# A change to a kernel

A Trainium2 kernel in raw Bass. Each change is traced through the code before it is run; then its result is given, and at the end why.

## The inputs

The reference program's inputs, by name, type and shape:

~~~text
L0_attn_x: float32 [1, 4096, 256]
L0_attn_Wq: float32 [256, 256]
L0_attn_bq: float32 [256]
L0_attn_Wk: float32 [256, 256]
L0_attn_bk: float32 [256]
L0_attn_Wv: float32 [256, 256]
L0_attn_bv: float32 [256]
L0_attn_Wo: float32 [256, 256]
L0_attn_bo: float32 [256]
L0_attn_dp_w1: float32 [256, 128]
L0_attn_dp_b1: float32 [128]
L0_attn_ln_g: float32 [128]
L0_attn_ln_b: float32 [128]
L0_attn_dp_w2: float32 [128, 1]
L0_attn_dp_b2: float32 [1]
L0_attn_g_w1: float32 [1, 16]
L0_attn_g_b1: float32 [16]
L0_attn_g_w2: float32 [16, 1]
L0_attn_g_b2: float32 [1]
L0_ffn_w_shared_in: float32 [256, 512]
L0_ffn_w_shared_out: float32 [256, 256]
L0_ffn_w1_shared: float32 [256, 512]
L0_ffn_w2: float32 [8, 256, 256]
L0_ffn_w_gate: float32 [256, 8]
L0_ffn_gate_bias: float32 [8]
L0_c: float32 [1, 256]
L0_wmod: float32 [256, 1536]
L1_attn_Wq: float32 [256, 256]
L1_attn_Wk: float32 [256, 256]
L1_attn_Wv: float32 [256, 256]
L1_attn_Wb: float32 [256, 4]
L1_attn_Wgamma: float32 [256, 4]
L1_attn_rot_logit: float32 [4]
L1_attn_conv_q: float32 [256, 4]
L1_attn_conv_k: float32 [256, 4]
L1_attn_conv_v: float32 [256, 4]
L1_attn_o_norm_w: float32 [64]
L1_attn_Wo: float32 [256, 256]
L1_attn_frac_conv_w: float32 [4, 256, 2]
L1_attn_frac_gate_w: float32 [256, 1]
L1_attn_frac_gate_b: float32 [1]
L1_attn_mixer_norm_w: float32 [256]
L1_ffn_weight_q: int8 [256, 256]
L1_ffn_weight_scale: float32 [256]
L1_ffn_bias: float32 [256]
L1_c: float32 [1, 256]
L1_wmod: float32 [256, 1536]
~~~

## The kernel

This version passes the check below. Parts that the changes do not touch are left out, as marked.

~~~python
import concourse.bass as bass
from concourse import mybir
from contextlib import ExitStack
F32 = mybir.dt.float32
BF16 = mybir.dt.bfloat16
ACT = mybir.ActivationFunctionType
ALU = mybir.AluOpType
AX = mybir.AxisListType
P = 128
S, E = 4096, 256
T = S // P
G = S // 512
J = 4
EH = E // P
# ... lines 15 to 19 left out
class Steps:
    def __init__(self, *names, back=1):
        self.primed = back * len(names)
        self.at = {n: i + 1 for i, n in enumerate(names)}
        self.n = len(names)
    def __call__(self, turn, name):
        return turn * self.n + self.primed + self.at[name]
# ... lines 27 to 42 left out
    k["ident"] = sb("ident", [P, P], F32)
# ... lines 44 to 114 left out
def project(nc, k, d, sem, x_res, v17, HD, qk_dram):
    FV = Steps("stats", "aggr", "rstd", "xn")
    FA = Steps("std", "hT")
    FM = Steps("tp")
    V = Steps("r1_0", "r1_1", "r1_2", "r1_3", "v", "haggr", "hrstd", "hn")
    A = Steps("hi_0", "mid_0", "hi_1", "mid_1", "hi_2", "mid_2", "hi_3", "mid_3", "hstd")
    M = Steps("qk_0", "qk_1", "qk_2", "qk_3", "vh_0", "vh_1", "vh_2", "vh_3")
    with ExitStack() as st:
        def sb(n, s, t=F32):
            return st.enter_context(nc.sbuf_tensor(f"project_{n}", s, t))
# ... lines 125 to 132 left out
        xn = sb("xn", [P, J, E])
        hT = sb("hT", [P, EH, 512])
# ... lines 135 to 137 left out
        tp = ps("tp", [P, EH, 512]); qkp = ps("qkp", [P, 2, 512]); vhp = ps("vhp", [P, 4, 512])
# ... lines 139 to 367 left out
def attention(nc, k, d, sem, v17, qk_dram, ot_dram, gate=None, later_loads=None):
# ... lines 369 to 382 left out
    def halves(n, half):
        ca, ka, wa = block_of(n, 2 * half)
        cb, kb, wb = block_of(n, 2 * half + 1)
# ... lines 386 to 405 left out
    with ExitStack() as st:
        def sb(n, s, t=F32):
            return st.enter_context(nc.sbuf_tensor(f"attn_{n}", s, t))
# ... lines 409 to 533 left out
        def _(dve):
# ... lines 535 to 551 left out
            def stream(h, r):
                for e in range(NM):
                    count, slot = entry_count(h, e), (r + e) % 3
# ... lines 555 to 567 left out
        def _(pe):
# ... lines 569 to 584 left out
                nc.tensor.transpose(MS[slot][0:T, 0:P], nm[:], k["ident"][:]).then_inc(max_scores, 1)
            def entry(h, b, r, e):
                slot = (r + e) % 3
# ... lines 588 to 666 left out
NEXP = 8
# ... lines 668 to 687 left out
def layer0_out(nc, k, d, sem, x_res, ot_dram, weights, later_loads=None):
    FV = Steps("rl_0", "rl_1", "att", "x1", "stats", "aggr", "rstd", "xn", back=0)
    FA = Steps("std", "hT", back=0)
# ... lines 691 to 693 left out
    A = Steps("exp", "sg_0", "sg_1", "sg_2", "sg_3")
    M = Steps("lg", "ab_0", "ab_1", "ab_2", "ab_3",
              *[n for j in range(J) for n in (f"sh_{j}", *[f"ex_{j}_{e}" for e in range(NEXP // 2)])])
    with ExitStack() as st:
        def sb(n, s, t=F32):
            return st.enter_context(nc.sbuf_tensor(f"l0out_{n}", s, t))
# ... lines 700 to 705 left out
        xn = sb("xn", [P, J, E]); hT = sb("hT", [P, EH, 512])
# ... lines 707 to 710 left out
        tp = ps("tp", [P, EH, 512]); ring = ps("ring", [P, 4, 512]); shp = ps("shp", [P, 512]); lgp = ps("lgp", [P, 512])
# ... lines 712 to 738 left out
        def _(act):
            act.wait_ge(eps_set, 1)
            def front(g):
# ... lines 742 to 765 left out
        def _(dve):
# ... lines 767 to 784 left out
            def residual(g):
# ... lines 786 to 791 left out
                dve.wait_ge(fvd, FV(g, "x1"))
# ... lines 793 to 796 left out
                dve.wait_ge(fvd, FV(g, "stats"))
# ... lines 798 to 801 left out
            def normalise(g):
                xt = x_res[:, bass.ds(g * J, J), :]
                dve.wait_ge(fad, FA(g, "std"))
                nc.vector.reciprocal(rs[:], sd[:]).then_inc(fvd, 1)
                dve.wait_ge(fvd, FV(g, "rstd"))
# ... lines 807 to 810 left out
            def route(g):
                dve.wait_ge(md, M(g, "lg"))
                lg = lgp[:, 0:J * NEXP].rearrange("p (j e) -> p j e", e=NEXP)
                nc.vector.tensor_reduce(lm[:, :, 0], lg, AX.X, ALU.max).then_inc(vd, 1)
                dve.wait_ge(vd, V(g, "lmax"))
                nc.vector.tensor_tensor(lx[:], lg, lm[:].broadcast_to([P, J, NEXP]), ALU.subtract).then_inc(vd, 1)
                dve.wait_ge(ad, A(g, "exp"))
                nc.vector.tensor_reduce(es[:, :, 0], lx[:], AX.X, ALU.add).then_inc(vd, 1)
                dve.wait_ge(vd, V(g, "esum"))
                nc.vector.reciprocal(er[:], es[:]).then_inc(vd, 1)
                dve.wait_ge(vd, V(g, "erec"))
                nc.vector.tensor_tensor(p[:], lx[:], er[:].broadcast_to([P, J, NEXP]), ALU.mult).then_inc(vd, 1)
# ... lines 823 to 828 left out
                nc.vector.tensor_tensor(eq[:], eq[:], lower[:].rearrange("p (o a) b -> p o a b", o=1)
                                        .broadcast_to([P, J, NEXP, NEXP]), ALU.mult).then_inc(vd, 1)
                dve.wait_ge(vd, V(g, "eqm"))
                nc.vector.tensor_tensor(gt[:], gt[:], eq[:], ALU.add).then_inc(vd, 1)
                dve.wait_ge(vd, V(g, "cnt"))
                nc.vector.tensor_reduce(rank[:], gt[:], AX.X, ALU.add).then_inc(vd, 1)
                dve.wait_ge(vd, V(g, "rank"))
                nc.vector.scalar_tensor_tensor(w[:], rank[:], 1.5, p[:], ALU.is_lt, ALU.mult).then_inc(vd, 1)
            def gate_hidden(g, i):
                dve.wait_ge(ad, A(g, f"sg_{i}"))
                nc.vector.tensor_tensor(sT[:, i, :], ring[:, 2 * (i % 2) + 1, :], sg[:, i % 2, :],
                                        ALU.mult).then_inc(vd, 1)
            def experts(g, j):
                xt = x_res[:, bass.ds(g * J, J), :]
                dve.wait_ge(md, M(g, f"sh_{j}"))
                nc.vector.tensor_tensor(xt[:, j, :], xt[:, j, :], (shp, lgp)[j % 2][:, 0:E],
                                        ALU.add).then_inc(vd, 1)
                for e in range(NEXP):
# ... lines 847 to 849 left out
                    nc.vector.scalar_tensor_tensor(xt[:, j, :], ring[:, e // 2, (e % 2) * E:(e % 2) * E + E],
                                                   w[:, j, e:e + 1], xt[:, j, :], ALU.mult, ALU.add).then_inc(vd, 1)
# ... lines 852 to 874 left out
        def _(pe):
            pe.wait_ge(scaled, 1)
            def project(g, first=False):
                if not first:
                    pe.wait_ge(fad, FA(g - 1, "hT"))
# ... lines 880 to 887 left out
            def turn_over(g):
                pe.wait_ge(fvd, FV(g, "xn"))
# ... lines 890 to 894 left out
            def network(g):
                pe.wait_ge(fad, FA(g, "hT"))
# ... lines 897 to 904 left out
                for i in range(4):
                    if i < 2:
                        pe.wait_ge(vd, V(g - 1, f"acc_{J - 1}_{NEXP}"))
                    else:
                        pe.wait_ge(vd, V(g, f"s_{i - 2}"))
# ... lines 910 to 948 left out
HB, DK = 4, 64
C = 32
CT = P // C
TAPS = 4
def layer1_weights(nc, d, sb, sem):
    wq = sb("front_wqkv", [P, EH, 3, E], F32); wl9 = sb("front_wl9", [P, EH, 9], F32); b9 = sb("front_b9", [1, 9], F32)
    cw = sb("front_cw", [P, 6, TAPS], F32); fw = sb("front_fw", [P, EH, 4, 2], F32); mw = sb("front_mw", [P, E], F32)
    mix = sb("front_mix", [P, HB], F32); trim = sb("front_trim", [P, C], F32)
    wl = sem("w4_loaded")
    def issue(sp):
        def w(dst, src):
            sp.dma_start(dst, src, allow_slow_non_contiguous=True).then_inc(wl, 16)
        for i, n in enumerate(("Wq", "Wk", "Wv")):
# ... lines 962 to 966 left out
        for i, n in enumerate(("conv_q", "conv_k", "conv_v")):
            w(cw[:, 2 * i:2 * i + 2, :], d[f"L1_attn_{n}"].rearrange("(h p) n -> p h n", p=P))
        for i in range(4):
            for h in range(EH):
                w(fw[:, h, i, :], d["L1_attn_frac_conv_w"][i, h * P:(h + 1) * P, :])
        w(mw[:], bcast(d["L1_attn_mixer_norm_w"], P))
        w(mix[:], bcast(d["L1_attn_rot_logit"], P))
# ... lines 974 to 989 stand in the diff
        def ps(n, s, t=F32):
            return st.enter_context(nc.psum_tensor(f"front_{n}", s, t))
        wq, wl9, b9, cw, fw, mw, mix, trim, wl = weights
        f1 = sb("f1", [P, EH]); omx = sb("omx", [P, HB])
# ... lines 994 to 1007 stand in the diff
        fx = sb("fx", [P, J, E]); junk = sb("junk", [P, E])
        tp = ps("tp", [P, EH, 512]); pr = ps("pr", [P, 2, 512]); nat = ps("nat", [P, 2, 512]); gp = ps("gp", [P, 2, 512])
        csl, xout = sem("cs_loaded"), [sem("kn_out"), sem("vk_out"), sem("a_out"), sem("qkT_out")]
# ... lines 1011 to 1017 stand in the diff
        sin_v = d["c_sin"].rearrange("(t p) f -> p t f", p=P)
        @block.sync
        def _(sp):
            for s in xout:
                sp.sem_inc(s, 16 * CT if s is xout[2] else 16)
            def load(g):
                tiles = bass.ds(g * J, J)
                sp.dma_start(cs[:, 0, :, :], cos_v[:, tiles, :]).then_inc(csl, 16)
                sp.dma_start(cs[:, 1, :, :], sin_v[:, tiles, :]).then_inc(csl, 16)
# ... lines 1027 to 1039 stand in the diff
                sp.wait_ge(bad, BA(g, f"qkT_{J - 1}"))
# ... lines 1041 to 1047 stand in the diff
            store(G - 1)
            for s in xout:
                sp.wait_ge(s, (16 * G + 16) * (CT if s is xout[2] else 1))
        @block.gpsimd
        def _(pool):
            nc.gpsimd.memset(eps[:, 0:1], LN_EPS)
            nc.gpsimd.memset(eps[:, 1:2], 1e-6)
            nc.gpsimd.memset(hT[:], 0.0)
            nc.gpsimd.memset(b9[:, 0:8], 0.0)
            nc.gpsimd.memset(pre[:], 0.0).then_inc(cleared, 1)
            pool.wait_ge(wl, NWL)
            pool.wait_ge(coef, 1)
            def heads(g):
                pool.wait_ge(aad, AA(g, "sig"))
                pool.wait_ge(bvd, BV(g - 1, "vb_3"))
                pool.wait_ge(bod, BO(g - 1, "kb"))
# ... lines 1064 to 1097 stand in the diff
                pool.sem_inc(pheld, 1)
                xt = x_res[:, bass.ds(g * J, J), :]
                nc.gpsimd.tensor_tensor(xt, xt, fx[:], ALU.add).then_inc(aod, 1)
            pool.sem_inc(bod, BO.primed)
# ... lines 1102 to 1108 left out
        def _(act):
            act.wait_ge(wl, NWL)
            nc.scalar.activation(mix[:], mix[:], ACT.Sigmoid).then_inc(mixed, 1)
            act.wait_ge(coef, 1)
            act.wait_ge(cleared, 1)
# ... lines 1114 to 1121 stand in the diff
                act.wait_ge(aad, AA(g, "halo"))
                act.wait_ge(amd, AM(g, "tp"))
                for h in range(EH):
                    last = nc.scalar.activation(hT[:, h, 8:], tp[:, h, :], ACT.Identity,
                                                bias=k["mod1"][:, h:h + 1], scale=k["mod1"][:, 2 + h:3 + h])
                last.then_inc(aad, 1)
# ... lines 1128 to 1136 stand in the diff
                act.wait_ge(bod, BO(g - 1, "bt"))
                nc.scalar.activation(lg[:], pr[:, 0, 0:J * 9].rearrange("p (j e) -> p j e", e=9), ACT.Sigmoid)
                nc.scalar.activation(gam[:, bass.ds(g * J, J), :],
                                     pr[:, 0, 0:J * 9].rearrange("p (j e) -> p j e", e=9)[:, :, 4:8],
                                     ACT.Sigmoid).then_inc(aad, 1)
            def mixer_squares(g):
                act.wait_ge(amd, AM(g, "ftp"))
                for j in range(J):
                    if j:
                        act.wait_ge(fsq, J * g + j + J)
                    nc.scalar.activation(junk[:], tp[:, j // 2, (j % 2) * E:(j % 2) * E + E], ACT.Square,
                                         accum_out=fss[:, j:j + 1]).then_inc(fsq, 1)
            def mixer_spread(g):
                act.wait_ge(fsq, J * g + 2 * J)
# ... lines 1151 to 1161 stand in the diff
                nc.scalar.activation(ssd[:], ss[:], ACT.Sqrt, bias=eps[:, 1:2]).then_inc(bad, 1)
            def take_turned(g, j):
                act.wait_ge(bmd, BM(g, f"qkT_{j}"))
                act.wait_ge(xout[3], 16 * g + 16)
                nc.scalar.activation(qkG[:, j, :], pr[:, j % 2, :], ACT.Copy).then_inc(bad, 1)
            def turn(g, front, back):
                if front:
                    spread_and_halo(g)
                if back:
                    take_heads(g - 1, 0)
                    take_heads(g - 1, 1)
                if front:
                    modulate(g)
# ... lines 1175 to 1186 stand in the diff
                        take_turned(g - 1, j)
# ... lines 1188 to 1196 stand in the diff
            turn(0, True, False)
            with act.Fori(1, G) as g:
                turn(g, True, True)
            turn(G, False, True)
        @block.vector
        def _(dve):
            dve.wait_ge(mixed, 1)
            dve.wait_ge(wl, NWL)
            nc.vector.tensor_scalar(omx[:], mix[:], -1.0, 1.0, ALU.mult, ALU.add)
            nc.vector.tensor_tensor(mw[:], mw[:], k["ga1"][:], ALU.mult)
            nc.vector.tensor_reduce(f1[:], fw[:, :, :, 1], AX.X, ALU.add).then_inc(sw2, 1)
# ... lines 1208 to 1213 stand in the diff
                    last = nc.vector.bn_stats(st6[:, j, :], xt[:, j, :])
                last.then_inc(avd, 1)
                dve.wait_ge(avd, AV(g, "stats"))
                dve.sem_inc(held, 1)
                for j in range(J):
                    last = nc.vector.bn_aggr(mv[:, j, :], st6[:, j, :])
                last.then_inc(avd, 1)
            def normalise(g):
                xt = x_res[:, bass.ds(g * J, J), :]
                dve.wait_ge(aad, AA(g, "std"))
                nc.vector.reciprocal(rs[:], sd[:]).then_inc(avd, 1)
                dve.wait_ge(avd, AV(g, "rstd"))
                for j in range(J):
# ... lines 1227 to 1256 stand in the diff
                dve.wait_ge(avd, AV(g, "frr"))
                nc.vector.tensor_tensor(frg[:], frr[:], lg[:, :, 8], ALU.mult).then_inc(avd, 1)
                dve.wait_ge(avd, AV(g, "frg"))
                dve.wait_ge(aod, AO(g - 1, "fx"))
                for j in range(J):
                    last = nc.vector.scalar_tensor_tensor(fx[:, j, :], tp[:, j // 2, (j % 2) * E:(j % 2) * E + E],
                                                          frg[:, j:j + 1], mw[:], ALU.mult, ALU.mult)
                last.then_inc(avd, 1)
            def take_values(g, j):
                if j == 0:
                    dve.wait_ge(bod, BO(g, "bt"))
                    dve.wait_ge(xout[1], 16 * g + 16)
                dve.wait_ge(bmd, BM(g, f"nat_{j}"))
                nc.vector.tensor_tensor(vk[:, j, :, 0:DK], nat[:, 1, 0:E].rearrange("p (h c) -> p h c", h=HB),
# ... lines 1271 to 1312 stand in the diff
                if back:
                    take_values(g - 1, 0)
                if front:
                    normalise(g)
# ... lines 1317 to 1335 stand in the diff
            dve.sem_inc(bvd, BV.primed)
            turn(0, True, False)
            with dve.Fori(1, G) as g:
                turn(g, True, True)
            turn(G, False, True)
        @block.tensor
# ... lines 1342 to 1347 stand in the diff
                    for j in range(J):
                        last = nc.tensor.transpose(tp[:, h, j * P:(j + 1) * P], xn[:, j, h * P:(h + 1) * P],
                                                   k["ident"][:])
                last.then_inc(amd, 1)
            def project(g):
                pe.wait_ge(aad, AA(g, "hT"))
                for m in range(6):
                    if m >= 2:
                        pe.wait_ge(aad, AA(g, f"pre_{m - 2}"))
                    for h in range(EH):
                        last = nc.tensor.matmul(pr[:, m % 2, :], wq[:, h, m // 2, (m % 2) * P:(m % 2) * P + P],
                                                hT[:, h, 8:], start=(h == 0), stop=(h == 1))
                    last.then_inc(amd, 1)
            def rates(g):
                pe.wait_ge(aad, AA(g, "pre_4"))
                for j in range(J):
                    dst = pr[:, 0, j * 9:j * 9 + 9]
                    nc.tensor.matmul(dst, k["ones"][0:1, :], b9[:], start=True, stop=False)
                    for h in range(EH):
# ... lines 1367 to 1379 stand in the diff
                    pe.wait_ge(aad, AA(g, "silu_5"))
                if j:
                    pe.wait_ge(bad, BA(g, f"X_{j - 1}"))
                    pe.wait_ge(bvd, BV(g, f"vb_{j - 1}"))
                for m in range(6):
                    last = nc.tensor.transpose(nat[:, m // 4, (m % 4) * P:(m % 4) * P + P],
                                               acc[:, 0, m, j * P:(j + 1) * P], k["ident"][:])
                last.then_inc(bmd, 1)
            def turn_rotated(g, j, last_group):
                if j == 0:
                    pe.wait_ge(bvd, BV(g, "nrm"))
                if j >= 2:
                    pe.wait_ge(bad, BA(g, f"qkT_{j - 2}"))
                elif last_group:
                    pe.wait_ge(bad, BA(g - 1, "qkT_3"))
                else:
                    pe.wait_ge(aad, AA(g + 1, "sig"))
# ... lines 1397 to 1414 stand in the diff
                    turn_heads(g - 1, 1)
                if front:
                    turn_over(g)
                if back:
                    turn_heads(g - 1, 2)
                    turn_heads(g - 1, 3)
# ... lines 1421 to 1427 stand in the diff
                        turn_rotated(g - 1, j, not front)
                        square(g - 1, j - 1)
                    square(g - 1, J - 1)
            pe.sem_inc(amd, AM.primed)
            pe.sem_inc(bmd, BM.primed)
# ... lines 1433 to 1436 left out
def solve_chunks(nc, k, d, sem, a_dram, tt_dram):
    with ExitStack() as st:
        AF = st.enter_context(nc.sbuf_tensor("AF", [P, J, C, C], F32))
        TT = st.enter_context(nc.sbuf_tensor("TT", [P, J, C, C], F32))
        tmp = [st.enter_context(nc.sbuf_tensor(f"tmp{i}", [P, J, C - 1, C - 1], F32)) for i in range(2)]
# ... lines 1442 to 1444 left out
        def _(sp):
            sp.dma_start(AF[:], a_dram.rearrange("g c j h i x -> (g c j) h i x")).then_inc(al, 16)
            sp.wait_ge(row, C - 1)
            for g in range(G):
                for c in range(CT):
                    r = CT * J * g + J * c
                    sp.dma_start(tt_dram[J * g:J * g + J, HB * c:HB * c + HB, :].rearrange("t h x -> t (h x)"),
                                 TT[r:r + J, :, :, :].rearrange("p h c i -> p (h c i)")).then_inc(out, 16)
            sp.wait_ge(out, 16 * G * CT)
        @block.gpsimd
        def _(pool):
            nc.gpsimd.memset(TT[:], 0.0).then_inc(unit, 1)
            pool.wait_ge(unit, 1)
            nc.gpsimd.memset(TT[:].rearrange("p t c i -> p t (c i)")[:, :, 0:C * C:C + 1], 1.0).then_inc(unit, 1)
        @block.vector
        def _(dve):
            dve.wait_ge(unit, 2)
            dve.wait_ge(al, 16)
            for i in range(1, C):
# ... lines 1464 to 1469 left out
                nc.vector.tensor_reduce(TT[:, :, 0:i, i], buf, AX.X, ALU.add).then_inc(row, 1)
def delta_rule(nc, k, d, sem, gam, o_all, kn_dram, vk_dram, qk_dram, tt_dram):
# ... lines 1472 to 1476 left out
    MT_ = Steps("ob", "rec_0", "rec_1", "rec_2", "rec_3", "o", back=2)
    LB = 11
    with ExitStack() as st:
        def sb(n, s, t=F32):
            return st.enter_context(nc.sbuf_tensor(f"delta_{n}", s, t))
# ... lines 1482 to 1508 left out
        def _(sp):
# ... lines 1510 to 1513 left out
            def load(t, b):
                one = bass.ds(t, 1)
                q = loaded[b]
                sp.dma_start(KN[b][:].rearrange("p h c -> p (h c)"), kn_dram[:, one, :]).then_inc(q, 16)
                sp.dma_start(VK[b][:].rearrange("p h c -> p (h c)"), vk_dram[:, one, :]).then_inc(q, 16)
                sp.dma_start(QK[b][:].rearrange("p a b c -> p (a b c)"), qk_dram[:, one, :]).then_inc(q, 16)
                for c in range(CT):
# ... lines 1521 to 1523 left out
                    sp.dma_start(TTb[b][r, :, r], tt_dram[one, HB * c:HB * c + HB, :]
                                 .rearrange("o h (x i) -> x (o h) i", i=C)).then_inc(q, 16)
# ... lines 1526 to 1552 left out
        def _(act):
# ... lines 1554 to 1556 left out
            def front_uw(t, b):
                act.wait_ge(mf, MF(t, "uw"))
                act.wait_ge(mt_, MT_(t - 2, "ob"))
                nc.scalar.activation(UW[b][:].rearrange("p h c -> p (h c)"), uwp[:], ACT.Copy).then_inc(af, 1)
# ... lines 1561 to 1573 left out
            def tail(t, b):
                act.wait_ge(mt_, MT_(t, "o"))
                act.sem_inc(aheld, 1)
                nc.scalar.activation(o_all[:, bass.ds(t, 1), :].rearrange("p o c -> p (o c)"), op[:, 0:E],
                                     ACT.Copy).then_inc(at_, 1)
# ... lines 1579 to 1590 left out
        def _(dve):
# ... lines 1592 to 1596 left out
            for par in range(2):
                nc.vector.tensor_tensor(GM[:, :, par, :, :].rearrange("p t c a -> p t c a"),
# ... lines 1599 to 1601 left out
                                        .broadcast_to([P, T, CT, 2]), ALU.mult).then_inc(gm_done, 1)
            dve.wait_ge(gm_mm, 1)
            nc.vector.tensor_copy(gall[:], rp[:, 0:T * CT * 2]).then_inc(gm_cp, 1)
# ... lines 1605 to 1607 left out
            def f_at(t, b):
                dve.wait_ge(mf, MF(t, "at"))
                dve.wait_ge(mt_, MT_(t - 2, "ob"))
                nc.vector.tensor_tensor(atm[b][:].rearrange("p (a b) c -> p b a c", b=2),
                                        atp[:, :, 0:2 * P].rearrange("p b (a c) -> p b a c", a=2),
                                        causal[:].rearrange("p (a b c) -> p a b c", a=1, b=1)
                                        .broadcast_to([P, 2, 2, P]), ALU.mult).then_inc(df, 1)
            def f_qe(t, b):
                dve.wait_ge(mf, MF(t, "qe"))
                dve.wait_ge(mt_, MT_(t - 2, "o"))
                nc.vector.tensor_tensor(QE[b][:], QK[b][:, :, 1, :], qep[:, 0:2 * P]
                                        .rearrange("p (a c) -> p a c", a=2), ALU.subtract).then_inc(df, 1)
# ... lines 1620 to 1744 left out
def layer1_back(nc, k, d, sem, x_res, o_all, out):
    V1, A1, M1 = Steps("ss", "rr", "on", "x3"), Steps("sq", "ostd", "oT"), Steps("otp", "wo")
    V2, A2, O2 = Steps("stats", "aggr", "rstd", "xn"), Steps("std"), Steps("hm", "ha")
    V3, M3, O3 = Steps("amax", "xs", "ri", "qr", "q", "qT", "y", "out"), Steps("qtp", "lin"), Steps("x3b")
    with ExitStack() as st:
        def sb(n, s, t=F32):
            return st.enter_context(nc.sbuf_tensor(f"back_{n}", s, t))
# ... lines 1752 to 1756 left out
        SQ = sb("SQ", [P, J, E]); ss = sb("ss", [P, J * HB]); osd = sb("osd", [P, J * HB]); rr = sb("rr", [P, J * HB, 1])
        on = sb("on", [P, J, E]); oT = sb("oT", [P, EH, 512])
        st6 = sb("st6", [P, J, 6]); mv = sb("mv", [P, J, 2]); sd = sb("sd", [P, J]); rs = sb("rs", [P, J])
        xn = sb("xn", [P, J, E]); h4 = sb("h4", [P, J, E])
# ... lines 1761 to 2009 left out
def build(nc, d, out):
# ... lines 2011 to 2013 left out
    vk = nc.dram_tensor("vk_beta", [P, T, 2 * E], F32, kind="Internal").ap()
# ... lines 2015 to 2018 left out
        def sb(n, s, t):
            return st.enter_context(nc.sbuf_tensor(n, s, t))
        def sem(n):
            return st.enter_context(nc.semaphore(n))
# ... lines 2023 to 2079 left out
~~~

## The check

Each version is built for the chip and then run in the instruction-level simulator with its race detector on. The run must end, and the outputs must be finite and agree with the reference within bounds. A version can fail by a data race, a semaphore race, a deadlock, NaN or inf, wrong values, a read of memory that it has not written, or a refusal by the build. The simulator fills memory that was never written with NaN and refuses most reads of bytes that still belong to an earlier tile.

## Change 1, to the kernel above

~~~diff
--- before.py
+++ after.py
@@ -974,16 +974,16 @@
         w(trim[:], d["c_trim"])
     return (wq, wl9, b9, cw, fw, mw, mix, trim, wl), issue
 def layer1_front(nc, k, d, sem, x_res, gam, kn_dram, vk_dram, a_dram, qk_dram, weights):
-    AV = Steps("stats", "aggr", "rstd", "xn", *[f"fr_{h}_{t}" for t in range(5) for h in range(2)],
-               *[f"cv_{m}_{t}" for a in (0, 2, 4) for t in range(TAPS) for m in (a, a + 1)], "frr", "frg", "frx")
-    BV = Steps(*[f"vb_{j}" for j in range(J)], "t1", "t2", "t3", "t4", "ra", "rb", "sc", "ro", "ss", "rr", "nrm",
-               *[f"A_{j}" for j in range(J)])
-    AA = Steps("std", "halo", "hT", *[f"pre_{m}" for m in range(6)], "sig", *[f"silu_{m}" for m in range(6)], "fstd")
-    BA = Steps(*[f"X_{j}" for j in range(J)], "sq", "sstd", *[f"qkT_{j}" for j in range(J)])
+    AV = Steps("stats", "aggr", "rstd", "xn",
+               *[f"cv_{m}_{t}" for a in (0, 2, 4) for t in range(TAPS - 1) for m in (a, a + 1)], "frr", "frg", "frx")
+    BV = Steps(*[f"vb_{j}" for j in range(J)], "te_0", "te_1", "to_0", "to_1", "ra", "rb", "ro", "ss", "rr", "nrm", "A")
+    AA = Steps("std", "halo", "hT", *[f"pre_{m}" for m in range(6)], "fstd", "sig", *[f"silu_{m}" for m in range(6)])
+    BA = Steps(*[f"X_{j}" for j in range(J)], "own", "sq", "sstd", *[f"qkT_{j}" for j in range(J)])
     AM = Steps("tp", *[f"pr_{m}" for m in range(6)], "lg", "ftp")
-    BM = Steps(*[f"nat_{j}" for j in range(J)], "qkT_0", *[n for j in range(1, J) for n in (f"qkT_{j}", f"G_{j - 1}")], f"G_{J - 1}")
+    BM = Steps(*[f"nat_{j}" for j in range(J)], *[f"qkT_{j}" for j in range(J)], "G")
     AO = Steps("fx")
-    BO = Steps("bt", "cm", "sm", "t1", "t2", "t3", "t4", "ra", "rb", "sc", "ro", "m2", "kb")
+    BO = Steps("bt", "cos", "sin", "cos2", "m2", "kb")
+    SHIFTS = (0, 1, 2, 4, 8)
     with ExitStack() as st:
         def sb(n, s, t=F32):
             return st.enter_context(nc.sbuf_tensor(f"front_{n}", s, t))
@@ -994,14 +994,13 @@
         st6 = sb("st6", [P, J, 6]); mv = sb("mv", [P, J, 2]); sd = sb("sd", [P, J]); rs = sb("rs", [P, J])
         eps = sb("eps", [P, 2])
         xn = sb("xn", [P, J, E]); hT = sb("hT", [P, EH, 8 + 512])
-        fr = sb("fr", [P, 2, EH, 512])
+        taps = sb("taps", [P, EH, len(SHIFTS), P])
         pre = sb("pre", [P, 6, 3 + 512]); acc = sb("acc", [P, 2, 6, 512])
         lg = sb("lg", [P, J, 9]); bt4 = sb("bt4", [P, J, HB])
-        X = sb("X", [P, J, 2, HB, DK]); XR = sb("XR", [P, J, 2, HB, DK]); SQ = sb("SQ", [P, J, 2, HB, DK])
-        cs = sb("cs", [P, 2, J, 32]); csm = sb("csm", [P, 2, J, HB, 32])
-        tq = [sb(f"tq{i}", [P, J, HB, 32]) for i in range(4)]
-        tk = [sb(f"tk{i}", [P, J, HB, 32]) for i in range(4)]
-        ss = sb("ss", [P, J, 2, HB]); ssd = sb("ssd", [P, J, 2, HB]); rr = sb("rr", [P, J, 2, HB, 1])
+        X = sb("X", [P, 2, J, HB, DK]); XR = sb("XR", [P, 2, J, HB, DK]); SQ = sb("SQ", [P, 2, J, HB, DK])
+        cs = sb("cs", [P, 2, J, 32]); csm = sb("csm", [P, 3, J, HB, 32])
+        te = sb("te", [P, 2, J * HB, 2, 32]); to = sb("to", [P, 2, J * HB, 2, 32])
+        ss = sb("ss", [P, 2, J, HB]); ssd = sb("ssd", [P, 2, J, HB]); rr = sb("rr", [P, 2, J, HB, 1])
         vk = sb("vk", [P, J, HB, 2 * DK]); m2 = sb("m2", [P, J, HB, C]); AB = sb("AB", [P, J, HB, C])
         fss = sb("fss", [P, J]); fsd = sb("fsd", [P, J]); frr = sb("frr", [P, J]); frg = sb("frg", [P, J])
         qkG = sb("qkG", [P, J, 4 * P])
@@ -1011,7 +1010,9 @@
         avd, aad, amd, aod = (sem(f"front_a_{e}") for e in ("dve", "act", "pe", "pool"))
         bvd, bad, bmd, bod = (sem(f"front_b_{e}") for e in ("dve", "act", "pe", "pool"))
         held, sheld, pheld = sem("p4_held"), sem("p4_sp_held"), sem("p4_pool_held")
+        theld = sem("p4_pe_held")
         sw2, fsq, cleared, mixed, coef = sem("w4_sum"), sem("frac_squares"), sem("cleared"), sem("mixed"), sem("coefs")
+        tap_set = sem("tap_diagonals")
         block = st.enter_context(nc.Block())
         NWL = 16 * 21
         cos_v = d["c_cos"].rearrange("(t p) f -> p t f", p=P)
@@ -1027,13 +1028,13 @@
             def store(g):
                 tiles = bass.ds(g * J, J)
                 sp.wait_ge(bvd, BV(g, "nrm"))
-                sp.dma_start(kn_dram[:, tiles, :], XR[:, :, 1, :, :].rearrange("p j h c -> p j (h c)"))\
+                sp.dma_start(kn_dram[:, tiles, :], XR[:, 1, :, :, :].rearrange("p j h c -> p j (h c)"))\
                     .then_inc(xout[0], 16)
                 sp.wait_ge(bod, BO(g, "kb"))
                 sp.sem_inc(sheld, 1)
                 sp.wait_ge(bvd, BV(g, f"vb_{J - 1}"))
                 sp.dma_start(vk_dram[:, tiles, :], vk[:].rearrange("p j h c -> p j (h c)")).then_inc(xout[1], 16)
-                sp.wait_ge(bvd, BV(g, f"A_{J - 1}"))
+                sp.wait_ge(bvd, BV(g, "A"))
                 for c in range(CT):
                     sp.dma_start(a_dram[bass.ds(g, 1), c, :, :, :, :].rearrange("o j h i x -> (o i) (j h) x"),
                                  AB[C * c:C * c + C, :, :, :].rearrange("p j h x -> p (j h) x")).then_inc(xout[2], 16)
@@ -1041,7 +1042,7 @@
                 sp.dma_start(qk_dram[:, tiles, :], qkG[:]).then_inc(xout[3], 16)
             load(0)
             with sp.Fori(0, G - 1) as g:
-                sp.wait_ge(bod, BO(g, "sm"))
+                sp.wait_ge(bod, BO(g, "cos2"))
                 sp.sem_inc(sheld, 1)
                 load(g + 1)
                 store(g)
@@ -1064,34 +1065,23 @@
                 pool.sem_inc(pheld, 1)
                 nc.gpsimd.tensor_copy(bt4[:], lg[:, :, 0:4]).then_inc(bod, 1)
                 mb = mix[:].rearrange("p (o h c) -> p o h c", o=1, c=1).broadcast_to([P, J, HB, 32])
-                ob = omx[:].rearrange("p (o h c) -> p o h c", o=1, c=1).broadcast_to([P, J, HB, DK])
                 pool.wait_ge(csl, 32 * g + 32)
-                pool.wait_ge(bvd, BV(g - 1, "t4"))
-                pool.wait_ge(bod, BO(g - 1, "t4"))
-                for i in range(2):
-                    nc.gpsimd.tensor_tensor(csm[:, i, :, :, :], cs[:, i, :, :].rearrange("p j (o c) -> p j o c", o=1)
+                pool.wait_ge(bvd, BV(g - 1, "to_1"))
+                pool.sem_inc(pheld, 1)
+                for slot, table in enumerate((0, 1, 0)):
+                    nc.gpsimd.tensor_tensor(csm[:, slot, :, :, :], cs[:, table, :, :].rearrange("p j (o c) -> p j o c", o=1)
                                             .broadcast_to([P, J, HB, 32]), mb, ALU.mult).then_inc(bod, 1)
-                pool.wait_ge(bad, BA(g, "X_3"))
-                pool.wait_ge(bod, BO(g, "sm"))
-                c_, s_ = csm[:, 0, :, :, :], csm[:, 1, :, :, :]
-                x1, x2 = X[:, :, 1, :, 0:DK:2], X[:, :, 1, :, 1:DK:2]
-                for o_, a_, b_ in ((0, x1, c_), (1, x2, s_), (2, x1, s_), (3, x2, c_)):
-                    nc.gpsimd.tensor_tensor(tk[o_][:], a_, b_, ALU.mult).then_inc(bod, 1)
-                pool.wait_ge(bod, BO(g, "t4"))
-                nc.gpsimd.tensor_tensor(tk[0][:], tk[0][:], tk[1][:], ALU.subtract).then_inc(bod, 1)
-                nc.gpsimd.tensor_tensor(tk[2][:], tk[2][:], tk[3][:], ALU.add).then_inc(bod, 1)
-                nc.gpsimd.tensor_tensor(X[:, :, 1, :, :], X[:, :, 1, :, :], ob, ALU.mult).then_inc(bod, 1)
-                pool.wait_ge(bod, BO(g, "sc"))
-                pool.wait_ge(bmd, BM(g - 1, "qkT_3"))
-                pool.wait_ge(xout[0], 16 * g + 16)
-                nc.gpsimd.tensor_tensor(XR[:, :, 1, :, 0:32], X[:, :, 1, :, 0:32], tk[0][:], ALU.add)
-                nc.gpsimd.tensor_tensor(XR[:, :, 1, :, 32:64], X[:, :, 1, :, 32:64], tk[2][:], ALU.add).then_inc(bod, 1)
+                pool.wait_ge(bvd, BV(g - 1, "A"))
+                pool.wait_ge(bod, BO(g, "bt"))
+                pool.sem_inc(pheld, 1)
                 bt = bt4[:].rearrange("p j (h o) -> p j h o", o=1)
                 nc.gpsimd.tensor_tensor(m2[:], trim[:].rearrange("p (a b c) -> p a b c", a=1, b=1)
                                         .broadcast_to([P, J, HB, C]), bt.broadcast_to([P, J, HB, C]),
                                         ALU.mult).then_inc(bod, 1)
                 pool.wait_ge(bvd, BV(g, "nrm"))
-                nc.gpsimd.tensor_tensor(vk[:, :, :, DK:], XR[:, :, 1, :, :], bt.broadcast_to([P, J, HB, DK]),
+                pool.wait_ge(xout[1], 16 * g + 16)
+                pool.sem_inc(pheld, 1)
+                nc.gpsimd.tensor_tensor(vk[:, :, :, DK:], XR[:, 1, :, :, :], bt.broadcast_to([P, J, HB, DK]),
                                         ALU.mult).then_inc(bod, 1)
             def mixer(g):
                 pool.wait_ge(avd, AV(g, "frx"))
@@ -1114,8 +1104,8 @@
             def spread_and_halo(g):
                 act.wait_ge(avd, AV(g, "aggr"))
                 nc.scalar.activation(sd[:], mv[:, :, 1], ACT.Sqrt, bias=eps[:, 0:1]).then_inc(aad, 1)
-                act.wait_ge(avd, AV(g - 1, "cv_5_3"))
-                act.wait_ge(amd, AM(g - 1, "lg"))
+                act.wait_ge(avd, AV(g - 1, f"cv_5_{TAPS - 2}"))
+                act.wait_ge(amd, AM(g - 1, "ftp"))
                 nc.scalar.activation(hT[:, :, 0:8], hT[:, :, 512:520], ACT.Copy)
                 nc.scalar.activation(pre[:, :, 0:3], pre[:, :, 512:515], ACT.Copy).then_inc(aad, 1)
             def modulate(g):
@@ -1128,9 +1118,11 @@
             def take_projections(g):
                 for m in range(6):
                     act.wait_ge(amd, AM(g, f"pr_{m}"))
+                    act.wait_ge(bmd, BM(g - 1, "nat_3"))
+                    nc.scalar.activation(acc[:, 0, m, :], pr[:, m % 2, :], ACT.Copy, scale=cw[:, m, TAPS - 1:TAPS])
                     nc.scalar.activation(pre[:, m, 3:], pr[:, m % 2, :], ACT.Copy).then_inc(aad, 1)
             def silu(g, m):
-                act.wait_ge(avd, AV(g, f"cv_{m}_3"))
+                act.wait_ge(avd, AV(g, f"cv_{m}_{TAPS - 2}"))
                 nc.scalar.activation(acc[:, 0, m, :], acc[:, 1, m, :], ACT.Silu).then_inc(aad, 1)
             def rates(g):
                 act.wait_ge(amd, AM(g, "lg"))
@@ -1151,11 +1143,18 @@
                 nc.scalar.activation(fsd[:], fss[:], ACT.Sqrt, bias=eps[:, 0:1], scale=1.0 / E).then_inc(aad, 1)
             def take_heads(g, j):
                 act.wait_ge(bmd, BM(g, f"nat_{j}"))
-                nc.scalar.activation(X[:, j, :, :, :].rearrange("p a h c -> p (a h c)"), nat[:, 0, :],
-                                     ACT.Copy).then_inc(bad, 1)
+                nc.scalar.activation(X[:, :, j, :, :].rearrange("p a h c -> p a (h c)"),
+                                     nat[:, 0, :].rearrange("p (a n) -> p a n", a=2), ACT.Copy).then_inc(bad, 1)
+            def own_share(g):
+                act.wait_ge(bad, BA(g, "X_3"))
+                act.wait_ge(bmd, BM(g - 1, "qkT_3"))
+                act.wait_ge(xout[0], 16 * g + 16)
+                act.wait_ge(bod, BO(g - 1, "kb"))
+                for h in range(HB):
+                    last = nc.scalar.activation(XR[:, :, :, h, :], X[:, :, :, h, :], ACT.Copy, scale=omx[:, h:h + 1])
+                last.then_inc(bad, 1)
             def head_squares(g):
                 act.wait_ge(bvd, BV(g, "ro"))
-                act.wait_ge(bod, BO(g, "ro"))
                 nc.scalar.activation(SQ[:], XR[:], ACT.Square).then_inc(bad, 1)
             def head_spread(g):
                 act.wait_ge(bvd, BV(g, "ss"))
@@ -1175,12 +1174,17 @@
                 if back:
                     take_heads(g - 1, 2)
                     take_heads(g - 1, 3)
+                    own_share(g - 1)
                 if front:
                     take_projections(g)
                 if back:
                     head_squares(g - 1)
+                if front:
+                    mixer_squares(g)
+                if back:
                     head_spread(g - 1)
                 if front:
+                    mixer_spread(g)
                     rates(g)
                 for j in range(J):
                     if back:
@@ -1188,9 +1192,6 @@
                     if front:
                         for m in ((0, 1), (2, 3), (4, 5), ())[j]:
                             silu(g, m)
-                if front:
-                    mixer_squares(g)
-                    mixer_spread(g)
             act.sem_inc(aad, AA.primed)
             act.sem_inc(bad, BA.primed)
             act.sem_inc(fsq, J)
@@ -1208,6 +1209,11 @@
             dve.wait_ge(sw2, 1)
             nc.vector.tensor_scalar(f1[:], f1[:], 2.0, None, ALU.add).then_inc(coef, 1)
             dve.wait_ge(coef, 1)
+            for h in range(EH):
+                for t in range(len(SHIFTS)):
+                    last = nc.vector.tensor_scalar(taps[:, h, t, :], k["ident"][:],
+                                                   fw[:, h, t - 1, 0:1] if t else f1[:, h:h + 1], None, ALU.mult)
+            last.then_inc(tap_set, 1)
             def statistics(g):
                 xt = x_res[:, bass.ds(g * J, J), :]
                 for j in range(J):
@@ -1227,30 +1233,16 @@
                     last = nc.vector.tensor_scalar(xn[:, j, :], xt[:, j, :], mv[:, j, 0:1], rs[:, j:j + 1],
                                                    ALU.subtract, ALU.mult)
                 last.then_inc(avd, 1)
-            def mixer_taps(g):
-                dve.wait_ge(aad, AA(g, "hT"))
-                for h in range(EH):
-                    nc.vector.tensor_scalar(fr[:, 0, h, :], hT[:, h, 8:], f1[:, h:h + 1], None,
-                                            ALU.mult).then_inc(avd, 1)
-                for t in range(1, 5):
-                    sh = 8 - 2 ** (t - 1)
-                    for h in range(EH):
-                        dve.wait_ge(avd, AV(g, f"fr_{h}_{t - 1}"))
-                        nc.vector.scalar_tensor_tensor(fr[:, t % 2, h, :], hT[:, h, sh:sh + 512], fw[:, h, t - 1, 0:1],
-                                                       fr[:, (t - 1) % 2, h, :], ALU.mult, ALU.add).then_inc(avd, 1)
             def convolve(g, a):
-                for t in range(TAPS):
+                for t in range(TAPS - 1):
                     for m in (a, a + 1):
                         if t == 0:
                             dve.wait_ge(aad, AA(g, f"pre_{m}"))
-                            dve.wait_ge(bmd, BM(g - 1, "nat_3"))
-                            nc.vector.tensor_scalar(acc[:, 0, m, :], pre[:, m, 0:512], cw[:, m, 0:1], None,
-                                                    ALU.mult).then_inc(avd, 1)
                         else:
                             dve.wait_ge(avd, AV(g, f"cv_{m}_{t - 1}"))
-                            nc.vector.scalar_tensor_tensor(acc[:, t % 2, m, :], pre[:, m, t:t + 512],
-                                                           cw[:, m, t:t + 1], acc[:, (t - 1) % 2, m, :],
-                                                           ALU.mult, ALU.add).then_inc(avd, 1)
+                        nc.vector.scalar_tensor_tensor(acc[:, (t + 1) % 2, m, :], pre[:, m, t:t + 512],
+                                                       cw[:, m, t:t + 1], acc[:, t % 2, m, :],
+                                                       ALU.mult, ALU.add).then_inc(avd, 1)
             def mixer_out(g):
                 dve.wait_ge(aad, AA(g, "fstd"))
                 nc.vector.reciprocal(frr[:], fsd[:]).then_inc(avd, 1)
@@ -1271,42 +1263,41 @@
                                         bt4[:, j, :].rearrange("p (h o) -> p h o", o=1)
                                         .broadcast_to([P, HB, DK]), ALU.mult).then_inc(bvd, 1)
             def rotate(g):
-                ob = omx[:].rearrange("p (o h c) -> p o h c", o=1, c=1).broadcast_to([P, J, HB, DK])
                 dve.wait_ge(bad, BA(g, "X_3"))
-                dve.wait_ge(bod, BO(g, "sm"))
-                c_, s_ = csm[:, 0, :, :, :], csm[:, 1, :, :, :]
-                x1, x2 = X[:, :, 0, :, 0:DK:2], X[:, :, 0, :, 1:DK:2]
-                for o_, a_, b_ in ((0, x1, c_), (1, x2, s_), (2, x1, s_), (3, x2, c_)):
-                    nc.vector.tensor_tensor(tq[o_][:], a_, b_, ALU.mult).then_inc(bvd, 1)
-                dve.wait_ge(bvd, BV(g, "t4"))
-                nc.vector.tensor_tensor(tq[0][:], tq[0][:], tq[1][:], ALU.subtract).then_inc(bvd, 1)
-                nc.vector.tensor_tensor(tq[2][:], tq[2][:], tq[3][:], ALU.add).then_inc(bvd, 1)
-                nc.vector.tensor_tensor(X[:, :, 0, :, :], X[:, :, 0, :, :], ob, ALU.mult).then_inc(bvd, 1)
-                dve.wait_ge(bvd, BV(g, "sc"))
-                dve.wait_ge(bmd, BM(g - 1, "qkT_3"))
-                nc.vector.tensor_tensor(XR[:, :, 0, :, 0:32], X[:, :, 0, :, 0:32], tq[0][:], ALU.add)
-                nc.vector.tensor_tensor(XR[:, :, 0, :, 32:64], X[:, :, 0, :, 32:64], tq[2][:], ALU.add).then_inc(bvd, 1)
+                dve.wait_ge(bod, BO(g, "cos2"))
+                Xp = X[:].rearrange("p a j h (c t) -> p a (j h) t c", t=2)
+                turns = csm[:].rearrange("p i j h c -> p (j h) i c")
+                for half, part, slots in ((0, te, slice(0, 2)), (1, to, slice(1, 3))):
+                    for a in range(2):
+                        nc.vector.tensor_tensor(part[:, a, :, :, :], Xp[:, a, :, half:half + 1, :]
+                                                .broadcast_to([P, J * HB, 2, 32]), turns[:, :, slots, :],
+                                                ALU.mult).then_inc(bvd, 1)
+                ev, od = (t[:].rearrange("p a n i c -> p (a n) i c") for t in (te, to))
+                dve.wait_ge(bvd, BV(g, "to_1"))
+                nc.vector.tensor_tensor(ev[:, :, 0, :], ev[:, :, 0, :], od[:, :, 0, :], ALU.subtract).then_inc(bvd, 1)
+                nc.vector.tensor_tensor(ev[:, :, 1, :], ev[:, :, 1, :], od[:, :, 1, :], ALU.add).then_inc(bvd, 1)
+                dve.wait_ge(bvd, BV(g, "rb"))
+                dve.wait_ge(bad, BA(g, "own"))
+                nc.vector.tensor_tensor(XR[:].rearrange("p a j h c -> p (a j h c)"),
+                                        XR[:].rearrange("p a j h c -> p (a j h c)"),
+                                        te[:].rearrange("p a n i c -> p (a n i c)"), ALU.add).then_inc(bvd, 1)
             def norms(g):
                 dve.wait_ge(bad, BA(g, "sq"))
                 nc.vector.tensor_reduce(ss[:], SQ[:], AX.X, ALU.add).then_inc(bvd, 1)
                 dve.wait_ge(bad, BA(g, "sstd"))
-                nc.vector.reciprocal(rr[:].rearrange("p j a h o -> p (j a h o)"),
-                                     ssd[:].rearrange("p j a h -> p (j a h)")).then_inc(bvd, 1)
+                nc.vector.reciprocal(rr[:].rearrange("p a j h o -> p (a j h o)"),
+                                     ssd[:].rearrange("p a j h -> p (a j h)")).then_inc(bvd, 1)
                 dve.wait_ge(bvd, BV(g, "rr"))
-                xf = XR[:].rearrange("p j a h c -> p (j a h) c")
-                nc.vector.tensor_tensor(xf, xf, rr[:].rearrange("p j a h o -> p (j a h) o")
+                xf = XR[:].rearrange("p a j h c -> p (a j h) c")
+                nc.vector.tensor_tensor(xf, xf, rr[:].rearrange("p a j h o -> p (a j h) o")
                                         .broadcast_to([P, J * 2 * HB, DK]), ALU.mult).then_inc(bvd, 1)
-            def mask_products(g, j):
-                if j == 0:
-                    dve.wait_ge(bod, BO(g, "m2"))
-                    dve.wait_ge(xout[2], 16 * CT * g + 16 * CT)
-                dve.wait_ge(bmd, BM(g, f"G_{j}"))
-                for c in range(CT):
-                    r = slice(C * c, C * c + C)
-                    last = nc.vector.tensor_tensor(AB[r, j, :, :].rearrange("p (a b) c -> p b a c", b=2),
-                                                   gp[r, :, 0:2 * P].rearrange("p b (a c) -> p b a c", a=2)[:, :, :, r],
-                                                   m2[r, j, :, :].rearrange("p (a b) c -> p b a c", b=2), ALU.mult)
-                last.then_inc(bvd, 1)
+            def mask_products(g):
+                by_bank = lambda t: t[:].rearrange("p j (a b) c -> p b (j a) c", b=2)
+                dve.wait_ge(bod, BO(g, "m2"))
+                dve.wait_ge(xout[2], 16 * CT * g + 16 * CT)
+                dve.wait_ge(bmd, BM(g, "G"))
+                nc.vector.tensor_tensor(by_bank(AB), gp[:, :, 0:J * DK].rearrange("p b (n c) -> p b n c", c=C),
+                                        by_bank(m2), ALU.mult).then_inc(bvd, 1)
             def turn(g, front, back):
                 if front:
                     statistics(g)
@@ -1317,19 +1308,17 @@
                 if back:
                     take_values(g - 1, 1)
                     take_values(g - 1, 2)
-                if front:
-                    mixer_taps(g)
-                if back:
                     take_values(g - 1, 3)
                     rotate(g - 1)
-                for i in range(3):
-                    if front:
-                        convolve(g, 2 * i)
-                    if back:
-                        if i == 0:
-                            norms(g - 1)
-                        for j in ((), (0,), (1, 2, 3))[i]:
-                            mask_products(g - 1, j)
+                if front:
+                    convolve(g, 0)
+                if back:
+                    norms(g - 1)
+                if front:
+                    convolve(g, 2)
+                    convolve(g, 4)
+                if back:
+                    mask_products(g - 1)
                 if front:
                     mixer_out(g)
             dve.sem_inc(avd, AV.primed)
@@ -1342,6 +1331,7 @@
         def _(pe):
             pe.wait_ge(wl, NWL)
             pe.wait_ge(cleared, 1)
+            pe.wait_ge(tap_set, 1)
             def turn_over(g):
                 pe.wait_ge(avd, AV(g, "xn"))
                 for h in range(EH):
@@ -1367,13 +1357,14 @@
                         last = nc.tensor.matmul(dst, hT[:, h, 8 + j * P:8 + (j + 1) * P], wl9[:, h, :],
                                                 start=False, stop=(h == 1))
                 last.then_inc(amd, 1)
-            def turn_mixer(g):
-                pe.wait_ge(avd, AV(g, "fr_1_4"))
+            def mix(g):
                 for j in range(J):
                     for h in range(EH):
                         o = (j % 2) * E + h * P
-                        last = nc.tensor.transpose(tp[:, j // 2, o:o + P], fr[:, 0, h, j * P:(j + 1) * P],
-                                                   k["ident"][:])
+                        for t, shift in enumerate(SHIFTS):
+                            a = 8 + j * P - shift
+                            last = nc.tensor.matmul(tp[:, j // 2, o:o + P], hT[:, h, a:a + P], taps[:, h, t, :],
+                                                    start=(t == 0), stop=(t == len(SHIFTS) - 1))
                 last.then_inc(amd, 1)
             def turn_heads(g, j):
                 if j == 0:
@@ -1397,18 +1388,23 @@
                 for pair in range(2):
                     for i, a in ((0, 1), (1, 0)):
                         last = nc.tensor.transpose(pr[:, j % 2, (2 * pair + i) * P:(2 * pair + i + 1) * P],
-                                                   XR[:, j, a, 2 * pair:2 * pair + 2, :]
+                                                   XR[:, a, j, 2 * pair:2 * pair + 2, :]
                                                    .rearrange("p h c -> p (h c)"), k["ident"][:])
                 last.then_inc(bmd, 1)
             def square(g, j):
                 pe.wait_ge(bad, BA(g, f"qkT_{j}"))
-                if j:
-                    pe.wait_ge(bvd, BV(g, f"A_{j - 1}"))
-                for h in range(HB):
-                    r = slice(DK * (h % 2), DK * (h % 2) + DK)
-                    kT = qkG[r, j, (h // 2) * 2 * P:(h // 2) * 2 * P + P]
-                    last = nc.tensor.matmul(gp[:, h % 2, (h // 2) * P:(h // 2) * P + P], kT, kT, start=True, stop=True)
-                last.then_inc(bmd, 1)
+                if j == 0:
+                    pe.wait_ge(bvd, BV(g - 1, "A"))
+                pe.sem_inc(theld, 1)
+                for c in range(CT):
+                    for h in range(HB):
+                        r = slice(DK * (h % 2), DK * (h % 2) + DK)
+                        a = (h // 2) * 2 * P + C * c
+                        o = j * DK + (h // 2) * C
+                        kT = qkG[r, j, a:a + C]
+                        last = nc.tensor.matmul(gp[C * c:C * c + C, h % 2, o:o + C], kT, kT, start=True, stop=True)
+                if j == J - 1:
+                    last.then_inc(bmd, 1)
             def turn(g, front, back):
                 if back:
                     turn_heads(g - 1, 0)
@@ -1421,7 +1417,7 @@
                 if front:
                     project(g)
                     rates(g)
-                    turn_mixer(g)
+                    mix(g)
                 if back:
                     turn_rotated(g - 1, 0, not front)
                     for j in range(1, J):
~~~

### Trace

1. Hunks in order.
- Step names: AV loses `fr_*` and the fourth tap; BV has `te/to/ra/rb/ro/ss/rr/nrm/A`; AA moves `fstd` before `sig`; BA gains `own`; BM ends in one `G`; BO has six names.
- Buffers: `fr`, `tq`, `tk` go; `taps`, `te`, `to` come; `csm` has three slots; X, XR, SQ, ss, ssd, rr put the q/k axis first.
- Semaphores: `theld`, `tap_set`.
- SP: `kn` slice, wait on `A`, load behind `cos2`.
- Pool: key rotation gone, three table products, `m2`, `kb` with new waits.
- ACT: halo waits `ftp`; last tap into `acc[:, 0]`; `own_share`; mixer work moved earlier.
- DVE: `taps` built, `mixer_taps` gone, three-tap convolve, joint rotate, one `mask_products`.
- PE: `mix` matmuls into `tp`; `square` with 32x32 outputs.

2. Counts. BV has 4+4+3+3+1 = 15 names. DVE increments four `vb`, four in the rotate loops, `ra`, `rb`, `ro`, `ss`, `rr`, `nrm`, `A`, so 15 in that order. `BV(-1,"A")` = -15+15+15 = 15, which is the primed value. BO has 6: `bt`, three tables, `m2`, `kb`. BM has 9: four nat, four qkT, then `G` only at `j == J - 1`; PE issues qkT_3 before square(3). BA: X_0..3, own, sq, sstd, qkT, as ACT's turn runs. AA: std, halo, hT, pre, fstd, sig, silu; `mixer_spread(g)` precedes `rates(g)`. AV: for a, three taps, two m, matching the nested loops. All agree.

3. Space. Removed: `fr` 8192 B and tq/tk 16384 B. Added: te/to 16384, taps 2*5*128*4 = 5120, csm 2048. The total shrinks.

4. Is `taps` right and ready? `tensor_scalar(taps[:, h, t, :], k["ident"][:], ...)` yields diagonals; f1 is covered by `dve.wait_ge(coef, 1)`, fw by `wl`. The last one increments `tap_set`, and PE waits for it. The writer of `ident` is in unprinted lines, though other passes use it too. In `mix`, hT is [channel, token] and taps [channel, channel], so the product is [token, channel]. Shift 8 at j=0 starts at a=0, in the halo. Old offsets `8 - 2 ** (t - 1)` are shifts 1, 2, 4, 8: same sum. Each five-matmul group finishes before the next start in that bank, and the Trainium skill's PSUM page says a start clears bits, not data. Earlier sums survive.

5. Who else touches hT and tp? PE has waited on `hT(g)` in project, so the modulate read of tp is over. DVE's frx(g) and ACT's squares precede xn(g+1), which `turn_over(g+1)` awaits. hT is rewritten only after `AM(g - 1, "ftp")`, after every reader. The removed `fr_1_4` wait guarded only `fr`.

6. Convolution. ACT writes `acc[:, 0, m]` with tap 3, then pre, and increments on the second; the activation queue is strict FIFO. t=0 reads slot 0, writes 1; t=1 reads 1, writes 0; t=2 reads 0, writes 1; silu reads 1. Taps 0,1,2 read pre at offsets 0,1,2, and tap 3 is the unshifted value. Does the early write to slot 0 meet PE's transposes of the previous group? `BM(g - 1, "nat_3")` closes it. Slot 1 at t=0 against silu(g-1): pre_m(g) is later on ACT. `ACT.Copy` with a [P,1] scale is new in the printed lines; ACTIVATE takes a pointer scale, and no printed rule excludes it for Copy. A small builder risk remains.

7. own_share. It writes XR for both halves. Earlier XR readers include the kn DMA (xout[0] at 16g+16 means g stores plus the priming 16), PE (`qkT_3` of g-1) and Pool (`kb` of g-1); these are all waited. omx is written before `coef`, which ACT awaits. DVE's ro waits `own`. `take_heads` rewrites X behind nat_0(g), which needs silu_5(g), hence cv_5_2(g), which follows rotate(g-1) on DVE. The removed `BO(g,"ro")` wait in head_squares belonged to Pool's removed writes.

8. Rotation values. te = even*(cos, sin), to = odd*(sin, cos), since slots are cos, sin, cos. `ra` gives even*cos - odd*sin, `rb` even*sin + odd*cos, as before. Flattened XR (a j h 64) equals te (a n i 32). In X, j has stride 256 and h 64, so (j h) merges; in csm 128 and 32, likewise. Operands have three free dims, as the old ones. The DVE read-after-write is behind `to_1` and `rb` waits.

9. Pool. csm is rewritten after `to_1(g-1)`, the last reader; `m2` after `A(g-1)`; vk's second half after xout[1]; bt4 is read after `bt`. cs is reloaded only after `cos2(g)`. The DMA counts never have two generations in flight: nrm(g) follows own(g), which awaited store g-1; the vk, AB and qkG writes await theirs.

10. square. At j=0,c=0,h=0: rows 0-63, columns a=0..31, output partitions 0-31, bank 0, o=0. At j=3,c=3,h=3: rows 64-127, a=256+96=352, output partitions 96-127, bank 1, o=192+32=224. Could two row tiles write one bank? h%2 picks both row half and bank, so rows 0-63 always go to bank 0 and rows 64-127 to bank 1. The tensor engine page admits output starts at 0/32/64/96. Within each output partition range of a bank the columns are disjoint, each matmul its own group. gp reuse waits `A` of the previous group at j=0; DVE reads only after `G`, and matmuls complete in order, so the single increment covers all 64.

11. mask_products. gp index n = 2j + h//2; AB as (j a) with a = h//2, b = h%2; j stride 128, a stride 64 merge. Shapes are [P,2,8,32] for all three, with one PSUM input. Each partition holds its own chunk's block, matching old slices. AB's DMA waits `A`.

12. Can the moved ACT work lock? Turn g: ACT needs nat_3(g-1), then pre; PE's project and rates need hT and pre_m, then mix gives ftp. ACT's head_squares needs ro, which needs own and cos2(g-1), both earlier. mixer_squares needs ftp; head_spread needs ss, after convolve(g,0), which needs pre and no silu. rates needs bt(g-1). turn_rotated needs sig(g) and nrm(g-1), with ftp already issued. `kb(g-1)` needs nrm(g-1), before frx(g)'s AO wait. SP's load(g) needs store(g-2), all past. The pool loop order is unprinted, but heads then mixer runs. In turn G, the first two rotated writes wait `BA(g - 1, "qkT_3")`.

13. pr: rates(g) is read at `sig`, pr bank 1 at pre_5; PE writes bank 0 again only behind sig(g). The later position of `sig` only strengthens this.

14. Weighing: no fault found. The riskiest new access is the narrow-tile write of `gp` in `square`, closed by bank and row half both following `h % 2`, and by `pe.wait_ge(bvd, BV(g - 1, "A"))`. Residual doubt lies in builder rules for the 64x32 tile and the Copy scale pointer. The forecast is a pass.

Verdict before the run: it passes the check (chance of passing: 80 in 100).

### Result

The version read memory that it had not written, or went out of bounds.

~~~text
RuntimeError: Attempt to read data for sbuf tensor front_lg (id: 127) accessed memory that's potentially conflicting with
  - project_wqk (line 124, 
~~~

## Trying a fix

The message, cut after `project_wqk (line 124,`, says that a read of `front_lg` (id 127) met bytes still belonging to that earlier tensor, so `lg` was read before its first write. The DVE reads `lg[:, :, 8]` in `mixer_out`, behind only `AA(g, "fstd")` and its own `frr`. Formerly `sig` preceded `fstd` in `AA`, so that wait covered `lg`. The change puts `fstd` before `sig` and `mixer_spread(g)` before `rates(g)`. In turn 0 `fstd` is therefore signalled before the Sigmoid writes `lg`. A repair must order `frg` behind `sig(g)`. Waiting for `sig` instead of `fstd` covers both and keeps the new ACT order. The other printed reader, the `bt4` copy, already waits for `sig`, as does PE before reusing `pr`; no like slip shows there.

~~~diff
--- before.py
+++ after.py
@@ -1245,5 +1245,5 @@
                                                        ALU.mult, ALU.add).then_inc(avd, 1)
             def mixer_out(g):
-                dve.wait_ge(aad, AA(g, "fstd"))
+                dve.wait_ge(aad, AA(g, "sig"))
                 nc.vector.reciprocal(frr[:], fsd[:]).then_inc(avd, 1)
                 dve.wait_ge(avd, AV(g, "frr"))
~~~

`sig` is the next ACT count after `fstd`, so one wait covers both `fsd` and `lg`, and no count or space changes. `rates(g)` needs PE's `lg`, Pool's `bt(g-1)` and `ss(g-1)` through `head_spread`, all ahead of `mixer_out(g)`, so no cycle appears. The next write of `lg` lies behind `xn(g+1)`, which follows `frg(g)`. The remaining risk is a second fault hidden by the early stop, in the narrow matmuls or in left-out lines. Chance of passing: 85 in 100.

The patched version passed the check.

The run confirms that waiting for `sig` in `mixer_out` is enough for this check; the patched version was not run on a chip. It cures the fault and keeps the new ACT order. The `frr` reciprocal, which needs only `fsd`, can no longer overlap the Sigmoid. "as does PE before reusing `pr`" is safe but loosely put: `project` waits for `hT`, whose count for the next group lies above `sig` of this one, and `turn_rotated` names `sig` only in its `else` branch.

## Why change 1 failed

The rule is from the code: a wait on a counted semaphore covers only work issued up to the increment that it names. Before the change `sig` was 10 and `fstd` 17 in `AA`, so the wait for `fstd` covered `lg` as well.

Later turns reach `mixer_out(g)` through `mask_products(g - 1)`, whose `G` follows a transpose that waits for the current group's `sig`; turn 0 has no such path. A chip could be harmed too, since nothing there orders the read, and the Trainium skill's ScalarE page puts Sqrt and Sigmoid in different table sets.

The trace in hindsight. Step 14 was false: "no fault found". Step 13 stopped short: "The later position of `sig` only strengthens this." That holds for `pr`, but the step never asked which waits on the now earlier `fstd` had relied on it coming last. Step 2 confirmed that the new AA order matched ACT's issue order, which is true but says nothing of what each threshold now covers. Step 12 went through the moved ACT work for deadlock only. No step visited `mixer_out`'s read of `lg`.

The printed code was enough. Tracing `turn(0, True, False)` would have shown that DVE has no other wait reaching `sig`, while a steady turn hides the gap through `G`.

To carry over. When a change moves a step earlier in a counted semaphore order, list every wait on that step and check each buffer read after it against what is still issued before it. Do so for the first turn too, where the other half's waits are absent.
